# A change to a kernel

A Trainium2 kernel in raw Bass. Each change is traced through the code before it is run; then its result is given, and at the end why.

## The inputs

From the reference program:

~~~python
kernel_name = 'mk_sandwich_d1_jaxref_r8_119b2f'
~~~

The reference program's inputs, by name, type and shape:

~~~text
L0_attn_x_bld: float32 [4, 1024, 128]
L0_attn_Wq: float32 [128, 16, 64]
L0_attn_Wkv_down: float32 [128, 32]
L0_attn_Wk_up: float32 [32, 16, 64]
L0_attn_Wv_up: float32 [32, 16, 64]
L0_attn_Wout: float32 [16, 64, 128]
L0_ffn_ln1_g: float32 [128]
L0_ffn_ln1_b: float32 [128]
L0_ffn_Wqkv: float32 [128, 384]
L0_ffn_Wproj: float32 [128, 128]
L0_ffn_ln2_g: float32 [128]
L0_ffn_ln2_b: float32 [128]
L0_ffn_Wgate: float32 [128, 8]
L0_ffn_W1: float32 [8, 128, 512]
L0_ffn_b1: float32 [8, 512]
L0_ffn_W2: float32 [8, 512, 128]
L0_ffn_b2: float32 [8, 128]
~~~

## The kernel

This version passes the check below. Parts that the changes do not touch are left out, as marked.

~~~python
from contextlib import ExitStack
import concourse.bass as bass
from concourse import mybir
F32 = mybir.dt.float32
F32R = mybir.dt.float32r
BF16 = mybir.dt.bfloat16
U32 = mybir.dt.uint32
ALU = mybir.AluOpType
ACT = mybir.ActivationFunctionType
AX = mybir.AxisListType
P = 128
BANK = 512
BATCH, SEQ, DIM = 4, 1024, 128
TOK = BATCH * SEQ
BLOCKS = TOK // P
SB = SEQ // P
# ... lines 17 to 19 left out
GROUP = 4
# ... lines 21 to 30 left out
RING = 4
# ... lines 32 to 35 left out
    def __init__(self, sem, start=0, per=0, short=0):
        self.sem, self.start, self.per, self.short = sem, start, per, short
# ... lines 38 to 55 left out
def norm_pieces(r):
    names = [("stats", 0), ("stats", 1), ("moments", 0), ("variance", 0), SPACE, SPACE, SPACE, ("root", 0)]
    names += [("newton", j) for j in range(5)] + [("apply", 0), ("apply", 1)]
    return [name and ("norm", (*name, r)) for name in names]
def norm_steps():
    return (norm_pieces(0) + [("norm", ("x1", 0, 0))] + norm_pieces(1) + norm_pieces(2)
            + [("norm", ("gain", 0, 2)), ("norm", ("gain", 1, 2))])
def post_steps():
    steps = [("turn x", 0), SPACE, SPACE, ("project", 0), ("project", 1), SPACE]
    steps = [step and ("post", step) for step in steps]
    steps += norm_pieces(0) + [("norm", ("gain", 0, 0)), ("norm", ("gain", 1, 0))]
# ... lines 67 to 84 left out
def shares(quads, items, places, sums):
    widths = [BANK - off for _, _, off in quads]
    costs = [TILE_COST + len(heads) * (qb + 1) * P for heads, qb in items]
    work = [2 * max(2 * P, widths[n]) + (4 if sums else 2) * widths[n - 1] + PLACE_COST
            for n in range(len(quads)) for _ in range(2)]
    due, done = [], 0
    for place in range(2 * len(quads)):
        part = min(1, sum(work[:place + 1]) / sum(work[:places]))
        while done < len(items) and sum(costs[:done + 1]) <= part * sum(costs) + TILE_COST:
# ... lines 94 to 96 left out
def pass_steps(layer, first, last):
    quads = [(c, kb, off) for c in range(CHUNKS) for kb, off in key_blocks(c)]
    steps, after = [], []
# ... lines 100 to 106 left out
    def finish(g, c):
        if layer.sums:
            return [(g, "inverse", (c, m), None) for m in range(CB)] + [(g, "scale", c, None)]
# ... lines 110 to 117 left out
    def aside(many):
        for _ in range(many):
# ... lines 120 to 165 left out
    if not first:
        kinds = [(kind, what) for _, kind, what, _ in steps]
# ... lines 168 to 173 left out
class Layer:
    def __init__(self, name, scale, sums, v_width, q_dmas, sem):
        self.scale, self.sums, self.turns, self.v_width, self.q_dmas = scale, sums, not sums, v_width, q_dmas
# ... lines 177 to 179 left out
        count = [sum(tiled(kind, what) for _, kind, what, _ in pass_steps(self, first, last))
# ... lines 181 to 198 left out
        self.stack_in = [sem(f"{name}_stack_in{r}") for r in range(RING)]
        self.max_in = [sem(f"{name}_max_in{r}") for r in range(RING)]
def build(nc, t, dump=None):
    with ExitStack() as ctx:
        tensors = {}
        def sb(name, shape, dt=F32, scope=ctx):
            tensors[name] = scope.enter_context(nc.sbuf_tensor(name, shape, dt))
            return tensors[name]
        def sem(name):
            return ctx.enter_context(nc.semaphore(name))
# ... lines 209 to 218 left out
        xn = sb("xn", [P, BLOCKS, DIM])
        stats = sb("stats", [P, SB, 6])
        mean_var = sb("mean_var", [P, SB, 2])
        var_eps = sb("var_eps", [P, SB])
        root = sb("root", [P, SB])
        rstd = sb("rstd", [P, SB])
        newton = sb("newton", [P, SB])
# ... lines 226 to 228 left out
        q_stack = sb("q_stack", [P, RING, GROUP, SEQ], F32R, both)
# ... lines 230 to 235 left out
        with ExitStack() as first:
            xn_t = sb("xn_t", [P, TOK], F32, first)
            k_stack1 = sb("k_stack1", [P, RING, SEQ], F32R, first)
            v_blocks1 = sb("v_blocks1", [P, RING, SB, LATENT], F32, first)
# ... lines 240 to 254 left out
        v_blocks2 = sb("v_blocks2", [P, RING, SB, GROUP, HD2 + 1], F32, second)
# ... lines 256 to 264 left out
        k_stack2 = sb("k_stack2", [P, RING, GROUP, SEQ], F32R, second)
# ... lines 266 to 272 left out
            assert taken <= SB * (BATCH - 1) * DIM
            return room[:, taken - columns:taken]
        def routing(columns):
            return cut(columns * EXPERTS).rearrange("p (n e) -> p n e", e=EXPERTS)
        turned = cut(SEQ)
        h2_rows = cut(SB * (DIM + 1)).rearrange("p (n d) -> p n d", n=SB)
        wproj, wgate = cut(DIM), cut(EXPERTS)
        rank, first_slot, r0 = (routing(SB) for _ in range(3))
        three, picks = routing(3 * SB), routing(3 * SB)
        gates, r1, r2 = (three[:, SB * k:SB * (k + 1), :] for k in range(3))
        chosen = [routing(SB) for _ in range(TOPK)]
        mask = routing(SB + 1)
        before = routing(1)
        row_value = cut(SB)
        picked = cut(3 * TOPK * SB).rearrange("p (k v n) -> p k v n", k=TOPK, v=3)
        slot_of, put_at = (cut(TOPK * SB).rearrange("p (k n) -> p k n", k=TOPK) for _ in range(2))
        put_at = put_at.bitcast(U32)
        attn = x[:, SB * (BATCH - 1):, :]
        affine2 = affine1
        last_part = ctx.enter_context(ExitStack())
        w1 = sb("w1", [P, 2, HIDDEN], F32, last_part)
        w2 = sb("w2", [P, 2, HIDDEN // P, DIM], F32, last_part)
        b1_rows = sb("b1_rows", [EXPERTS * HIDDEN // P, P], F32, last_part)
# ... lines 296 to 301 stand in the diff
        hidden = sb("hidden", [P, 2, HIDDEN // P, BANK], F32, last_part)
        expert_out = sb("expert_out", [P, 2, SB, DIM], F32, last_part)
        fetched = sb("fetched", [P, TOPK, BLOCKS, DIM], F32, last_part)
        x1_back = sb("x1_back", [P, BLOCKS, DIM], F32, last_part)
        x1_dram = nc.dram_tensor("x1_scratch", [BATCH, SEQ, DIM], F32).ap()
        q_dram = nc.dram_tensor("q_scratch", [BATCH, 2, HEADS, HD2, SEQ], F32).ap()
        k_dram = nc.dram_tensor("k_scratch", [BATCH, 2, HEADS, HD2, SEQ], F32).ap()
        slots_in = nc.dram_tensor("slots_in", [EXPERTS * CAPACITY, DIM + 1], F32).ap()
        token_out = nc.dram_tensor("token_out", [TOPK * TOK, DIM], F32).ap()
        def tokens(dram, b):
            return dram[b].rearrange("(n p) d -> p n d", p=P)
        def blocks_of(b):
            return slice(SB * b, SB * (b + 1))
        x_in = [sem(f"x_in{b}") for b in range(BATCH)]
        w_loaded, consts, ones_rows = sem("w_loaded"), sem("consts"), sem("ones_rows")
        sp_turn = sem("sp_turn")
        dve_step, dve_turn = sem("dve_step"), sem("dve_turn")
        var_ready, root_ready, normed = sem("var_ready"), sem("root_ready"), sem("normed")
        pre_ready, pre_done, high_written = sem("pre_ready"), sem("pre_done"), sem("high_written")
        stored = sem("stored")
        a1 = Layer("a1", KDIM ** -0.5, True, LATENT, 3 * GROUP + 2, sem)
        a2 = Layer("a2", HD2 ** -0.5, False, HD2 + 1, 9, sem)
        a1.k_stack, a1.v_blocks = k_stack1, v_blocks1
        a2.k_stack, a2.v_blocks = k_stack2, v_blocks2
        FIRST_TILES, PRE_TILES = 4 + 3, 4 + 3 * BATCH
        QUADS = 12
        A1_TILES, A2_TILES = a1.all_tiles, a2.all_tiles
        mid_tiles = []
        for b in range(BATCH + 1):
            if b < BATCH:
                mid_tiles += [("h", b, 0)] + [("qkv", b, k) for k in range(4)]
            if b:
                mid_tiles += [("qk", b - 1, w) for w in range(2)]
        x1_ready, x1_stored, h_ready = sem("x1_ready"), sem("x1_stored"), sem("h_ready")
        mid_loaded = sem("mid_loaded")
        mid_ready, mid_act, mid_dve = sem("mid_ready"), sem("mid_act"), sem("mid_dve")
        qk_drained, qk_turned, qk_rounded = sem("qk_drained"), sem("qk_turned"), sem("qk_rounded")
        qk_stored = sem("qk_stored")
        cleared = sem("cleared")
        v_ones, stack_cleared = sem("v_ones"), sem("stack_cleared")
        late_loaded, b1_loaded = sem("late_loaded"), sem("b1_loaded")
        h2_ready, exp_in, exp_out, mask_ready = sem("h2_ready"), sem("exp_in"), sem("exp_out"), sem("mask_ready")
        zeroed, ids_ready, scattered, pool_turn = sem("zeroed"), sem("ids_ready"), sem("scattered"), sem("pool_turn")
        w_in2 = [sem(f"expert_w{k}") for k in range(2)]
        e_in = [sem(f"expert_in{k}") for k in range(2)]
        e_turned, e_turned_done = sem("expert_turned"), sem("expert_turned_done")
        hid_ready, hid_done, out_ready = sem("hidden_ready"), sem("hidden_done"), sem("out_ready")
# ... lines 349 to 354 stand in the diff
        block = ctx.enter_context(nc.Block())
        def passes(eng, do):
            do(0, True, False)
            with eng.Fori(1, BATCH - 1) as i:
                do(i, False, False)
            do(BATCH - 1, False, True)
        @block.gpsimd
        def _(pool):
            pool.memset(ident[:], 0.0).then_inc(consts, 1)
            pool.memset(late_key[:], 0.0).then_inc(consts, 1)
            pool.memset(upper[:], 1.0).then_inc(consts, 1)
            pool.memset(ones[:], 1.0).then_inc(consts, 1)
            pool.iota(token_no[:], [[P, SB]], base=1, channel_multiplier=1,
                      allow_small_or_imprecise_dtypes=True).then_inc(consts, 1)
            pool.wait_ge(consts, 5)
            pool.affine_select(out=ident[:], in_=ident[:], compare_op=ALU.not_equal, fill=1.0, base=0,
                               pattern=[[-1, P]], channel_multiplier=1).then_inc(consts, 1)
            diagonal = late_key[:, SEQ - P:]
            pool.affine_select(out=diagonal, in_=diagonal, compare_op=ALU.is_ge, fill=MASKED, base=0,
                               pattern=[[-1, P]], channel_multiplier=1).then_inc(consts, 1)
            pool.affine_select(out=upper[:], in_=upper[:], compare_op=ALU.is_ge, fill=0.0,
                               base=0, pattern=[[1, P]], channel_multiplier=-1).then_inc(consts, 1)
            pool.wait_ge(consts, 8)
            pool.memset(latent[STACK:P, :].bitcast(F32), 1.0).then_inc(ones_rows, 1)
            def mask(a):
                probs_ready = Tally(a.probs_ready, 2, UNITS * GROUPS)
                def slots(i, first, last):
                    probs_ready.turn(i)
                    for g, kind, what, quad in pass_steps(a, first, last):
# ... lines 384 to 387 left out
                        (c, kb, off), _ = what
                        exps = probs_ready.next(GROUP)
                        if kb >= CB * c:
                            pool.wait_ge(a.probs_ready, exps)
                            pool.sem_inc(a.mask_turn, 1)
                            part = probs[:, GROUP * (quad % 2):GROUP * (quad % 2 + 1), off:off + P]
                            pool.affine_select(out=part, in_=part, compare_op=ALU.is_ge, fill=0.0, base=0,
                                               pattern=[[0, GROUP], [1, P]], channel_multiplier=-1).then_inc(a.masked, 1)
                passes(pool, slots)
            def scatter(k, m, b):
                if m == 0:
                    pool.wait_ge(zeroed, 16 * 9)
                    pool.wait_ge(ids_ready, TOPK * b + k + 1)
                    pool.sem_inc(pool_turn, 1)
                pool.indirect_dma_start(
                    out=slots_in, out_offset=bass.IndirectOffsetOnAxis(ap=put_at[:, k, m:m + 1], axis=0),
                    in_=h2_rows[:, m, :], in_offset=None, bounds_check=EXPERTS * CAPACITY - 1,
                    oob_is_err=False).then_inc(scattered, 16)
            mask(a1)
            pool.wait_ge(a1.tile_done, 2 + A1_TILES)
            for rows in (slice(LATENT, 2 * LATENT), slice(2 * LATENT, P)):
                pool.memset(q_stack[rows].rearrange("p r h q -> p (r h q)").bitcast(F32), 0.0).then_inc(stack_cleared, 1)
            pool.wait_ge(qk_stored, 16 * 4 * BATCH)
            pool.wait_ge(stack_cleared, 2)
            for r in (2, 3):
                pool.memset(k_stack2[:, r].rearrange("p h q -> p (h q)").bitcast(F32), 1.0).then_inc(stack_cleared, 1)
            mask(a2)
            for kind, what in filter(None, post_steps()):
                if kind == "post" and what[0] == "scatter":
                    scatter(*what[1], BATCH - 1)
            for e in range(EXPERTS):
                pool.wait_ge(out_done, e + 1)
                for m in range(SB):
                    pool.indirect_dma_start(
# ... lines 422 to 427 stand in the diff
                sp.dma_start(x[:, blocks_of(b), :], tokens(t["x"], b)).then_inc(x_in[b], 16)
                if b == 0:
                    sp.dma_start(wq_raw, t["wq"].rearrange("d h k -> d (h k)")).then_inc(w_loaded, 16)
                    sp.dma_start(wk_raw, t["wk"].rearrange("c h k -> c (h k)")).then_inc(w_loaded, 16)
                    sp.dma_start(wv_raw, t["wv"].rearrange("c h k -> c (h k)")).then_inc(w_loaded, 16)
                    sp.dma_start(wout_raw, t["wout"].rearrange("(g two) k o -> (two k) g o", two=2)).then_inc(w_loaded, 16)
                    for r in range(3):
                        sp.dma_start(down3[:, r, :], t["wdown"]).then_inc(w_loaded, 16)
            for k, name in enumerate(("ln1_g", "ln1_b")):
                sp.dma_start(affine1[:, k, :], t[name].partition_broadcast(P)).then_inc(w_loaded, 16)
            def max_rows_in(a, r):
                for part in range(2):
                    n = GROUP * SB
                    sp.dma_start(q_stack[STACK + part:STACK + part + 1, r, :, :].bitcast(F32)
                                 .rearrange("p h (n q) -> p (h n) q", q=P),
                                 max_rows[n * part:n * (part + 1), :].bitcast(F32)).then_inc(a.max_in[r], 16)
            def store_x1(b):
                sp.wait_ge(x1_ready, SB * b + SB)
                sp.sem_inc(sp_turn, 1)
                sp.dma_start(x1_dram[bass.ds(b, 1)].rearrange("one (n p) d -> p (one n) d", p=P),
                             x[:, bass.ds(b * SB, SB), :]).then_inc(x1_stored, 16)
            def slots_of(a, stack_in):
# ... lines 450 to 464 left out
                def slots(i, first, last):
                    tile_done.turn(i, first)
                    at = -1
                    for g, kind, what, _ in pass_steps(a, first, last):
# ... lines 469 to 475 left out
                        if kind == "max rows":
                            sp.wait_ge(a.tile_done, done)
                            max_rows_in(a, (g + 1) % RING)
                            if first and not a.queries:
                                zero_slots(g)
                        elif a.queries and kind == "norm" and what[0] == "x1":
# ... lines 482 to 484 left out
            def stack_in1(g, b):
                done = a1.stack_in[g]
                for j in range(GROUP):
                    rows = slice(LATENT * j, LATENT * (j + 1))
                    for part, src in enumerate((q_high, q_high, q_low)):
                        sp.dma_start(q_stack[LATENT * part:LATENT * (part + 1), g, j, :].bitcast(F32),
# ... lines 491 to 494 left out
            def stack_in2(g, b):
                done = a2.stack_in[g]
                sp.wait_ge(qk_stored, 16 * 4 * BATCH)
                heads = slice(GROUP * g, GROUP * (g + 1))
                for part in range(4):
                    rows = slice(HD2 * part, HD2 * (part + 1))
                    for stack, dram, low in ((q_stack, q_dram, part // 2), (k_stack2, k_dram, part % 2)):
# ... lines 502 to 504 left out
            def zero_slots(r):
                rows, columns = q_stack[STACK - 64:STACK, r], GROUP * SEQ
                for dram in (slots_in, token_out):
                    part = dram.rearrange("s d -> (s d)")[64 * columns * r:64 * columns * (r + 1)]
                    sp.dma_start(part.rearrange("(p f) -> p f", p=64),
                                 rows.rearrange("p h q -> p (h q)").bitcast(F32)).then_inc(zeroed, 16)
                if r == 0:
                    rest = slots_in.rearrange("s d -> (s d)")[64 * columns * RING:].rearrange("(p f) -> p f", p=64)
                    sp.dma_start(rest, rows[:, 0, 0:EXPERTS * CAPACITY // 64].bitcast(F32)).then_inc(zeroed, 16)
            def router_in():
                sp.dma_start(wproj, t["wproj"]).then_inc(late_loaded, 16)
                sp.dma_start(wgate, t["wgate"]).then_inc(late_loaded, 16)
                for k, name in enumerate(("ln2_g", "ln2_b")):
                    sp.dma_start(affine2[:, k, :], t[name].partition_broadcast(P)).then_inc(late_loaded, 16)
            sp.wait_ge(pre_done, FIRST_TILES)
            sp.wait_ge(ones_rows, 1)
            slots_of(a1, stack_in1)
            sp.wait_ge(a1.tile_done, 2 + A1_TILES)
            sp.dma_start(wqkv[:], t["wqkv"]).then_inc(mid_loaded, 16)
            for k, name in enumerate(("rope_cos", "rope_sin")):
                sp.dma_start(rope[:, k, :, :], t[name].rearrange("(n p) j -> p n j", p=P)).then_inc(mid_loaded, 16)
            store_x1(BATCH - 1)
            for b in range(BATCH):
                for w, dram in enumerate((q_dram, k_dram)):
                    sp.wait_ge(mid_dve, 2 * b + w + 1)
                    for low, src in enumerate((qk_high, qk_low)):
                        sp.dma_start(dram[b, low].rearrange("h c q -> (h c) q"),
                                     src[:, w, :].bitcast(F32)).then_inc(qk_stored, 16)
            sp.wait_ge(qk_stored, 16 * 4 * BATCH)
            sp.wait_ge(stack_cleared, 6)
            sp.wait_ge(v_ones, 1)
            slots_of(a2, stack_in2)
            sp.wait_ge(a2.tile_done, 2 + A2_TILES)
            sp.wait_ge(zeroed, 16 * 9)
            sp.dma_start(b1_rows[:], t["b1"].rearrange("e (f p) -> (e f) p", p=P)).then_inc(b1_loaded, 16)
            def weights_in(e, k):
                sp.dma_start(w1[:, k, :], t["w1"][e]).then_inc(w_in2[k], 16)
                sp.dma_start(w2[:, k, :, :], t["w2"][e].rearrange("(f p) d -> p f d", p=P)).then_inc(w_in2[k], 16)
                sp.dma_start(b2[:, k, :], t["b2"][e].partition_broadcast(P)).then_inc(w_in2[k], 16)
            def expert_rows_in(e, k):
                sp.dma_start(expert_in[:, k, :, :],
                             slots_in[CAPACITY * e:CAPACITY * (e + 1), :].rearrange("(n p) d -> p n d", p=P)
                             ).then_inc(e_in[k], 16)
            weights_in(0, 0)
            weights_in(1, 1)
            sp.wait_ge(scattered, 16 * TOPK * BLOCKS)
            expert_rows_in(0, 0)
            expert_rows_in(1, 1)
            for b in range(BATCH):
                sp.dma_start(x1_back[:, blocks_of(b), :], tokens(x1_dram, b)).then_inc(x1_loaded, 16)
            for e in range(EXPERTS - 2):
                sp.wait_ge(out_done, e + 1)
                weights_in(e + 2, e % 2)
                expert_rows_in(e + 2, e % 2)
            for k in range(2):
                sp.wait_ge(out_stored[k], 16 * SB * EXPERTS // 2)
            for b in range(BATCH):
                for k in range(TOPK):
                    at = TOK * k + SEQ * b
                    sp.dma_start(fetched[:, k, blocks_of(b), :],
                                 token_out[at:at + SEQ, :].rearrange("(n p) d -> p n d", p=P)).then_inc(fetched_in[b], 16)
            for b in range(BATCH):
                sp.wait_ge(final_ready, SB * (b + 1))
                sp.dma_start(tokens(t["out"], b), x[:, blocks_of(b), :]).then_inc(stored, 16)
# ... lines 569 to 572 left out
        def _(act):
# ... lines 574 to 611 left out
            def exponentials(a):
# ... lines 613 to 618 left out
                def slots(i, first, last):
# ... lines 620 to 623 left out
                    for g, kind, what, quad in pass_steps(a, first, last):
                        if kind == "score":
# ... lines 626 to 630 left out
                            act.activation(probs[:, u % 8, off:], score_ps[:, u % 2, off:], ACT.Exp,
                                           scale=a.scale).then_inc(a.probs_ready, 1)
# ... lines 633 to 640 left out
                        elif kind == "norm" and what[0] == "root":
# ... lines 642 to 647 left out
            def rounded(b):
                if b:
                    act.wait_ge(qk_stored, 16 * 4 * b)
# ... lines 651 to 668 left out
                    for two in range(2):
                        last = copy(v_tokens[:, SB * b + 2 * m + two, :, 0:HD2],
                                    tile[:, two, 2 * DIM:3 * DIM].rearrange("p (h c) -> p h c", c=HD2))
                    last.then_inc(mid_act, 1)
                    if b == 0 and m % 2:
                        square_root()
                if b:
                    rounded(b - 1)
            rounded(BATCH - 1)
            exponentials(a2)
            square_root()
            gate_exp(BATCH - 1)
            act.wait_ge(b1_turned, 1)
            for e in range(EXPERTS):
                act.wait_ge(w_in2[e % 2], 48 * (e // 2 + 1))
                for c in range(2):
                    for f in range(HIDDEN // P):
                        unit = 8 * e + 4 * c + f
                        act.wait_ge(hid_ready, unit + 1)
                        if f == 0 and 2 * e + c >= 2:
                            act.wait_ge(out_ready, 2 * e + c - 1)
                        act.activation(hidden[:, c, f, :], score_ps[:, unit % 2, :], ACT.Gelu,
# ... lines 691 to 696 stand in the diff
            pe.wait_ge(w_loaded, 16 * 9)
            for g in range(8):
                last = pe.transpose(tile_ps[:, 0, P * g:P * (g + 1)], wq_raw[:, P * g:P * (g + 1)], ident[:])
            last.then_inc(pre_ready, 1)
            for w, raw in enumerate((wk_raw, wv_raw)):
                for g in range(8):
                    at = (8 * w + g) * LATENT
                    last = pe.transpose(tile_ps[:, 1, at:at + LATENT], raw[:, P * g:P * (g + 1)], ident[0:LATENT, 0:LATENT])
            last.then_inc(pre_ready, 1)
            pe.wait_ge(pre_done, 2)
            for h in range(HEADS):
                k = slice(KDIM * (h % 2), KDIM * (h % 2 + 1))
                col = BANK * (h % 2) + LATENT * (h // 2)
                last = pe.matmul(tile_ps[:, 0, col:col + LATENT], wq_t[k, h // 2, :], wkv_t[k, 0, h // 2, :],
                                 start=True, stop=True)
            last.then_inc(pre_ready, 1)
            for h in range(HEADS):
                k = slice(KDIM * (h % 2), KDIM * (h % 2 + 1))
                j, g = h % GROUP, h // GROUP
                col = BANK * (h % 2) + P * g
                last = pe.matmul(tile_ps[LATENT * j:LATENT * (j + 1), 1, col:col + P],
                                 wkv_t[k, 1, h // 2, :], wout_raw[k, h // 2, :], start=True, stop=True)
            last.then_inc(pre_ready, 1)
            def latents(b, n):
                pe.wait_ge(normed, SB * (b + 1))
                pe.wait_ge(pre_done, n - 1)
                for m in range(SB):
                    last = pe.transpose(tile_ps[:, n % 2, P * m:P * (m + 1)], xn[:, SB * b + m, :], ident[:])
# ... lines 725 to 745 left out
            def attention(a):
# ... lines 747 to 787 left out
                def values(r, c, kb, off, quad, ready):
                    r %= RING
# ... lines 790 to 833 left out
                def slots(i, first, last):
# ... lines 835 to 837 left out
                    for g, kind, what, quad in pass_steps(a, first, last):
# ... lines 839 to 841 left out
                        if g > at:
                            if not (last and g == 3):
                                pe.wait_ge(a.stack_in[(g + 1) % RING], 16 * a.q_dmas * (i + (1 if g < 3 else 2)))
# ... lines 845 to 848 left out
                        elif kind == "max":
                            max_scores((g + 1) % RING, *what)
# ... lines 851 to 892 left out
                if not a.queries:
                    for kind, what in filter(None, post_steps()):
# ... lines 895 to 974 left out
        def _(dve):
# ... lines 976 to 980 left out
            def caught():
                dve.wait_ge(dve_step, chain.base + chain.n)
            def link(ins):
                mark(ins)
                caught()
            def norm_piece(piece, j, src, out):
                half = range(CB * j, CB * (j + 1))
                if piece == "stats":
                    if j == 0:
                        dve.sem_inc(dve_turn, 1)
                    for n in half:
                        ins = dve.bn_stats(stats[:, n, :], src[:, n, :])
                    if j == 1:
                        mark(ins)
                elif piece == "moments":
                    caught()
                    dve.sem_inc(dve_turn, 1)
                    for n in range(SB):
                        ins = dve.bn_aggr(mean_var[:, n, :], stats[:, n, :])
                    mark(ins)
                elif piece == "variance":
                    caught()
                    dve.tensor_scalar(var_eps[:], mean_var[:, :, 1], EPS, None, ALU.add).then_inc(var_ready, 1)
                elif piece == "newton":
                    if j == 0:
                        dve.wait_ge(root_ready, norms.next())
                        mark(dve.reciprocal(rstd[:], root[:]))
                        return
                    caught()
                    if j == 1:
                        mark(dve.tensor_tensor(newton[:], rstd[:], rstd[:], ALU.mult))
                    elif j == 2:
                        mark(dve.tensor_tensor(newton[:], newton[:], var_eps[:], ALU.mult))
                    elif j == 3:
                        mark(dve.tensor_scalar(newton[:], newton[:], -0.5, 1.5, ALU.mult, ALU.add))
                    elif j == 4:
                        mark(dve.tensor_tensor(rstd[:], rstd[:], newton[:], ALU.mult))
                elif piece == "apply":
                    if j == 0:
                        caught()
                    for n in half:
                        ins = dve.tensor_scalar(out[:, n, :], src[:, n, :], mean_var[:, n, 0:1], rstd[:, n:n + 1],
                                                ALU.subtract, ALU.mult)
                    if j == 1:
                        mark(ins)
            def norm(src, b, out):
                for _, (piece, j, _) in filter(None, norm_pieces(0)):
                    norm_piece(piece, j, src[:, blocks_of(b), :], out[:, blocks_of(b), :])
                caught()
            def gain_piece(j, part, vectors, signal):
                caught()
                ins = dve.tensor_tensor(part, part, vectors[:, j, :].unsqueeze(1).broadcast_to([P, SB, DIM]),
                                        (ALU.mult, ALU.add)[j])
# ... lines 1034 to 1037 left out
            def mid_norm(what, b):
                piece, j, r = what
                part = bass.ds(b * SB, SB)
                if piece == "stats" and j == 0 and r == 1:
                    dve.wait_ge(x1_ready, SB * b + SB)
                if piece == "stats" and j == 0 and r == 2:
                    caught()
                if piece == "apply" and j == 0 and r == 2:
                    dve.wait_ge(x1_stored, 16 * b + 16)
                if piece == "gain":
                    gain_piece(j, x[:, part, :], affine1, h_ready)
                elif piece == "x1":
                    caught()
                    dve.tensor_tensor(x[:, part, :], x[:, part, :], xn[:, part, :], ALU.add).then_inc(x1_ready, SB)
                else:
                    norm_piece(piece, j, (xn, x, xn)[r][:, part, :], (xn, xn, x)[r][:, part, :])
            link(dve.memset(max_parts[:].rearrange("p a b -> p (a b)").bitcast(F32), 0.0))
            def first_norm(b):
                dve.wait_ge(x_in[b], 16)
                norm(x, b, xn)
# ... lines 1058 to 1074 left out
            def attention(a):
# ... lines 1076 to 1096 left out
                def max_scores(heads, qb):
# ... lines 1098 to 1100 left out
                    for at, h in enumerate(heads):
                        row = tile[:, BANK * at:BANK * at + keys]
                        ins = dve.tensor_tensor_reduce(row, row, late_key[:, SEQ - keys:], 1.0, MASKED, ALU.add, ALU.max,
                                                       max_of[:, h, qb:qb + 1])
                    ins.then_inc(a.tile_done, 1)
                def max_to_rows(last_use):
                    dve.wait_ge(a.tile_done, tile_done.base + tile_done.n)
                    flat = max_of[:].rearrange("p h n -> p (h n)")
                    dve.tensor_scalar(max_parts[:, 0, :], flat, -1.0, None, ALU.mult).then_inc(a.high_ready, 1)
                    dve.wait_ge(a.high_ready, high_ready.next())
                    dve.scalar_tensor_tensor(out=max_parts[:, 1, :], in0=flat, scalar=-1.0, in1=max_parts[:, 0, :].bitcast(F32),
                                             op0=ALU.mult, op1=ALU.subtract).then_inc(a.parts_ready, 1)
# ... lines 1113 to 1116 left out
                def inverse(c, m):
                    part = sum_inv[:, P * m:P * (m + 1)]
                    if m == 0:
                        dve.wait_ge(a.chunk_free, chunk_free.next())
                    ins = dve.reciprocal(part, part)
                    if m == CB - 1:
                        ins.then_inc(a.inverted, 1)
                def scale(g, c):
                    dve.wait_ge(a.inverted, inverted.next())
                    part = attended[:, g, BANK * c:BANK * (c + 1)]
                    dve.tensor_tensor(part, part, sum_inv[:], ALU.mult).then_inc(a.inverse_ready, 1)
                def turn(g, c):
# ... lines 1129 to 1133 left out
                    for m in range(CB):
                        ins = dve.tensor_tensor(out[:, m, :].rearrange("p (h v) -> p h v", h=GROUP), tile[:, m, :, 0:HD2],
                                                turn_inv[:, m, :, :].broadcast_to([P, GROUP, HD2]), ALU.mult)
# ... lines 1137 to 1150 left out
                def slots(i, first, last):
# ... lines 1152 to 1156 left out
                    for g, kind, what, quad in pass_steps(a, first, last):
                        if kind == "queries":
                            queries((a.stack_in[(g + 2) % RING], 16 * a.q_dmas * (i + (1 if g < 2 else 2))))
# ... lines 1160 to 1165 left out
                        elif kind == "scale":
                            scale(g % GROUPS, what)
                        elif kind == "turn":
                            turn(g % GROUPS, what)
                        elif kind == "norm" and a.queries:
# ... lines 1171 to 1173 left out
                        elif kind == "norm":
# ... lines 1175 to 1177 left out
                        elif kind == "project":
                            tile = next_tile()
                            half, back = what
                            dve.tensor_copy(xn[:, bass.ds((i + back) * SB + CB * half, CB), :],
                                            tile[:, 0:BANK].rearrange("p (n o) -> p n o", o=DIM)).then_inc(a.tile_done, 1)
                    if first and not a.queries:
# ... lines 1184 to 1187 left out
                        link(dve.memset(before, 0.0))
# ... lines 1189 to 1193 left out
                def post_norm(piece, j, _, b):
                    out = h2_rows[:, :, 0:DIM]
                    if piece == "stats" and j == 0:
                        dve.wait_ge(a.tile_done, tile_done.here())
                    if piece == "apply" and j == 0:
                        dve.wait_ge(scattered, 16 * TOPK * SB * b)
                    if piece == "gain":
                        gain_piece(j, out, affine2, h2_ready)
                    else:
                        norm_piece(piece, j, xn[:, bass.ds(b * SB, SB), :], out)
                def routing_step(name, j, b):
                    if name == "gates" and j == 0:
                        dve.wait_ge(exp_out, b + 1)
                        return dve.tensor_reduce(row_value, gates, AX.X, ALU.add)
                    caught()
                    if name == "gates":
                        if j == 1:
                            return dve.reciprocal(row_value, row_value)
                        return dve.tensor_tensor(gates, gates, wide(row_value), ALU.mult)
                    if name == "choose":
# ... lines 1214 to 1218 left out
                        if j == 2:
                            return dve.tensor_tensor(r2, r2, rank, ALU.mult)
# ... lines 1221 to 1223 left out
                    if name == "left":
                        if j == 0:
                            return dve.tensor_tensor(r1, gates, chosen[0], ALU.mult)
# ... lines 1227 to 1229 left out
                    if name == "number":
                        if j == 0:
                            return dve.tensor_scalar(r2, r1, float(CAPACITY), None, ALU.is_le)
                        return dve.tensor_tensor(r1, r1, first_slot, ALU.add)
                    if name == "place":
                        k = j // 2
                        kept = picked[:, :, 2, :]
                        if j < 2 * TOPK and j % 2 == 0:
                            of = chosen[k].unsqueeze(1).broadcast_to([P, 3, SB, EXPERTS])
                            return dve.tensor_tensor(picks.rearrange("p (v n) e -> p v n e", v=3), of,
                                                     three.rearrange("p (v n) e -> p v n e", v=3), ALU.mult)
                        if j < 2 * TOPK:
                            return dve.tensor_reduce(picked[:, k, :, :], picks.rearrange("p (v n) e -> p v n e", v=3), AX.X, ALU.add)
                        if j == 4:
                            dve.tensor_tensor(gate_of[:, :, bass.ds(b * SB, SB)], picked[:, :, 0, :], kept, ALU.mult)
                            return dve.tensor_tensor(slot_of, picked[:, :, 1, :], kept, ALU.mult)
                        if j == 5:
                            return dve.tensor_scalar(kept, kept, -float(EXPERTS * CAPACITY), float(EXPERTS * CAPACITY),
                                                     ALU.mult, ALU.add)
                        if j == 6:
                            return dve.tensor_tensor(slot_of, slot_of, kept, ALU.add)
                        return dve.tensor_copy(put_at, slot_of)
                def post(name, j, b):
# ... lines 1253 to 1256 left out
                    elif name == "project":
                        stream = xn[:, bass.ds(b * SB + CB * j, CB), :]
                        tile = tile[:, BANK * j:BANK * (j + 1)].rearrange("p (n o) -> p n o", o=DIM)
                        dve.tensor_tensor(stream, tile, stream, ALU.add).then_inc(a.tile_done, 1)
                    elif name == "logits":
                        logits = tile[:, 0:SB * EXPERTS].rearrange("p (n e) -> p n e", e=EXPERTS)
                        link(dve.tensor_reduce(row_value, logits, AX.X, ALU.max))
# ... lines 1264 to 1266 left out
                    elif name == "mask":
                        caught()
                        dve.tensor_tensor(mask[:, 0:SB, :], chosen[0], chosen[1], ALU.add).then_inc(mask_ready, 1)
                    elif name == "count":
                        counts = tile[:, 0:(SB + 1) * EXPERTS].rearrange("p (n e) -> p n e", e=EXPERTS)
                        link(dve.tensor_tensor(r1, counts[:, 0:SB, :], before.broadcast_to([P, SB, EXPERTS]), ALU.add))
                        dve.tensor_tensor(before, counts[:, SB:, :], before, ALU.add).then_inc(a.tile_done, 1)
                    elif name == "ids":
                        caught()
                        if j:
                            dve.wait_ge(scattered, 16 * SB * (TOPK * b + j))
                        ins = dve.tensor_scalar(h2_rows[:, :, DIM:DIM + 1], token_no[:].unsqueeze(2), float(TOK * j), None, ALU.add)
                        ins.then_inc(ids_ready, 1)
                        if j == TOPK - 1:
                            mark(dve.tensor_scalar(token_no[:], token_no[:], float(SEQ), None, ALU.add))
# ... lines 1282 to 1287 left out
                if not a.queries:
                    assert chain.n == POST_MARKS
                    for kind, what in filter(None, post_steps()):
                        if kind == "norm":
# ... lines 1292 to 1298 left out
            def rotate(b):
# ... lines 1300 to 1303 left out
                part_a, part_b = (rope_part[:, k, :, :].rearrange("p n (s j) -> p n s j", j=HD2 // 2) for k in range(2))
                t1, t2 = halves[0][:, :, :, 0, :], halves[0][:, :, :, 1, :]
                if b >= 2:
                    dve.wait_ge(mid_ready, mid_at("qk", b - 2, 1) + 1)
                dve.tensor_tensor(part_a, t1, cos, ALU.mult)
                link(dve.tensor_tensor(part_b, t2, sin, ALU.mult))
                link(dve.tensor_tensor(halves[1][:, :, :, 0, :], part_a, part_b, ALU.subtract))
                dve.tensor_tensor(part_a, t1, sin, ALU.mult)
                link(dve.tensor_tensor(part_b, t2, cos, ALU.mult))
                dve.tensor_tensor(halves[1][:, :, :, 1, :], part_a, part_b, ALU.add).then_inc(qk_turned, 1)
            def rest(b):
                if b:
                    dve.wait_ge(qk_stored, 16 * 4 * b)
                for w in range(2):
                    dve.wait_ge(qk_rounded, 2 * b + w + 1)
                    dve.tensor_tensor(qk_low[:, w, :], tile_ps[:, mid_at("qk", b, w) % 2, :],
                                      qk_high[:, w, :].bitcast(F32), ALU.subtract).then_inc(mid_dve, 1)
            for _, what in filter(None, norm_steps()):
                if what == ("apply", 0, 2):
                    dve.wait_ge(mid_loaded, 48)
                    rotate(0)
                mid_norm(what, BATCH - 1)
            for b in range(BATCH):
# ... lines 1327 to 1334 stand in the diff
            dve.wait_ge(cleared, 1)
            attention(a2)
            dve.wait_ge(b1_ready, 1)
            dve.tensor_copy(b1[:].rearrange("p e f -> p (e f)"), score_ps[:, 0, 0:EXPERTS * HIDDEN // P]).then_inc(b1_turned, 1)
            def expert_turned(e):
                dve.wait_ge(e_turned, e + 1)
                dve.tensor_copy(expert_in_t[:, e % 2, :], tile_ps[:, 0, :]).then_inc(e_turned_done, 1)
                number, past = expert_in[:, e % 2, :, DIM], sent_back[:, 0, :]
                link(dve.tensor_scalar(past, number, 0.5, float(2 * TOPK * TOK), ALU.is_lt, ALU.mult))
                link(dve.scalar_tensor_tensor(out=sent_back[:, 1, :], in0=number, scalar=-1.0, in1=past, op0=ALU.add, op1=ALU.add))
                link(dve.tensor_copy(out_at[:, e, :], sent_back[:, 1, :]))
            expert_turned(0)
            for e in range(EXPERTS):
                if e + 1 < EXPERTS:
                    if e:
                        dve.wait_ge(hid_ready, 8 * e)
                    expert_turned(e + 1)
                dve.wait_ge(out_ready, 2 * (e + 1))
                if e >= 2:
                    dve.wait_ge(out_stored[e % 2], 16 * SB * (e // 2))
# ... lines 1355 to 1361 stand in the diff
                    for n in range(SB * b, SB * (b + 1)):
# ... lines 1363 to 1371 stand in the diff
    angle = np.arange(SEQ, dtype=np.float32)[:, None] * freq
    return np.cos(angle).astype(np.float32), np.sin(angle).astype(np.float32)
_INS = {
    "x": "L0_attn_x_bld", "wq": "L0_attn_Wq", "wdown": "L0_attn_Wkv_down", "wk": "L0_attn_Wk_up",
    "wv": "L0_attn_Wv_up", "wout": "L0_attn_Wout", "ln1_g": "L0_ffn_ln1_g", "ln1_b": "L0_ffn_ln1_b",
    "wqkv": "L0_ffn_Wqkv", "wproj": "L0_ffn_Wproj", "ln2_g": "L0_ffn_ln2_g", "ln2_b": "L0_ffn_ln2_b",
    "wgate": "L0_ffn_Wgate", "w1": "L0_ffn_W1", "b1": "L0_ffn_b1", "w2": "L0_ffn_W2", "b2": "L0_ffn_b2",
}
def kernel(**inputs):
    import numpy as np
    import concourse.bacc as bacc
    from concourse.bass_utils import run_bass_kernel_spmd
    nc = bacc.Bacc("TRN2", target_bir_lowering=False, num_devices=1)
    arrays = {f"in_{k}": np.ascontiguousarray(inputs[name]) for k, name in _INS.items()}
    arrays["in_rope_cos"], arrays["in_rope_sin"] = rope_tables()
    t = {k[3:]: nc.dram_tensor(k, a.shape, F32, kind="ExternalInput").ap() for k, a in arrays.items()}
    t["out"] = nc.dram_tensor("out", [BATCH, SEQ, DIM], F32, kind="ExternalOutput").ap()
    build(nc, t)
    got = run_bass_kernel_spmd(nc, [arrays], core_ids=[0])
    return got.results[0]["out"]
~~~

## The check

Each version is built for the chip and then run in the instruction-level simulator with its race detector on. The run must end, and the outputs must be finite and agree with the reference within bounds. A version can fail by a data race, a semaphore race, a deadlock, NaN or inf, wrong values, a read of memory that it has not written, or a refusal by the build. The simulator fills memory that was never written with NaN and refuses most reads of bytes that still belong to an earlier tile. The race detector takes semaphore waits and drains, with what follows from them, as order. Queue order serves between TensorE's matmuls and transposes, except in the row-tile case below; on another engine it does not order a compute instruction's write after an earlier compute instruction's read, whatever the distance. It also counts as data races, when nothing orders them, two engines on one PSUM bank and 32-partition quadrant, reads included; two matmuls from different row tiles of one tiling mode into one bank and quadrant; and two Pool instructions in which different Q7 cores both read or both write the same 16 partitions, the cores being counted from each operand's start partition. A wait on an engine's compute instruction covers its earlier compute instructions. Most reads of SBUF or PSUM bytes last written under another tensor's name are refused, padding included.

## Change 1, to the kernel above

~~~diff
--- before.py
+++ after.py
@@ -296,6 +296,7 @@
         b1 = sb("b1", [P, EXPERTS, HIDDEN // P], F32, last_part)
         b2 = sb("b2", [P, 2, DIM], F32, last_part)
         expert_in = sb("expert_in", [P, 2, SB, DIM + 1], F32, last_part)
+        shift = sb("shift", [P, SB], F32, last_part)
         sent_back = sb("sent_back", [P, 2, SB], F32, last_part)
         out_at = sb("out_at", [P, EXPERTS, SB], U32, last_part)
         expert_in_t = sb("expert_in_t", [P, 2, CAPACITY], F32, last_part)
@@ -349,6 +350,7 @@
         out_done, out_stored = sem("out_done"), [sem(f"out_stored{k}") for k in range(2)]
         b1_ready, b1_turned = sem("b1_ready"), sem("b1_turned")
         fetched_in = [sem(f"fetched_in{b}") for b in range(BATCH)]
+        shift_ready, normed_last = sem("shift_ready"), sem("normed_last")
         x1_loaded, final_ready = sem("x1_loaded"), sem("final_ready")
         def mid_at(kind, b, k):
             return mid_tiles.index((kind, b, k))
@@ -422,6 +424,11 @@
                         out=token_out, out_offset=bass.IndirectOffsetOnAxis(ap=out_at[:, e, m:m + 1], axis=0),
                         in_=expert_out[:, e % 2, m, :], in_offset=None, bounds_check=TOPK * TOK - 1,
                         oob_is_err=False).then_inc(out_stored[e % 2], 16)
+            pool.wait_ge(x1_loaded, 16 * BATCH)
+            for b in range(BATCH):
+                part = blocks_of(b)
+                pool.wait_ge(normed_last, b + 1)
+                pool.tensor_tensor(x[:, part, :], x1_back[:, part, :], xn[:, part, :], ALU.add).then_inc(final_ready, SB)
         @block.sync
         def _(sp):
             for b in range(BATCH):
@@ -691,6 +698,11 @@
                                        bias=b1[:, e, f:f + 1]).then_inc(hid_done, 1)
             for b in range(BATCH):
                 square_root()
+                act.wait_ge(shift_ready, b + 1)
+                for n in range(SB):
+                    row = xn[:, SB * b + n, :]
+                    last = act.activation(row, row, ACT.Identity, bias=shift[:, n:n + 1], scale=rstd[:, n:n + 1])
+                last.then_inc(normed_last, 1)
         @block.tensor
         def _(pe):
             pe.wait_ge(consts, 8)
@@ -1327,8 +1339,6 @@
                 if b + 1 < BATCH:
                     rotate(b + 1)
                 rest(b)
-            dve.wait_ge(qk_stored, 16 * 4 * BATCH)
-            dve.wait_ge(stack_cleared, 2)
             for r in (0, 1):
                 dve.memset(k_stack2[:, r].rearrange("p h q -> p (h q)").bitcast(F32), 1.0).then_inc(stack_cleared, 1)
             dve.memset(value_ps[:], 0.0).then_inc(cleared, 1)
@@ -1355,7 +1365,6 @@
                 dve.wait_ge(w_in2[e % 2], 48 * (e // 2 + 1))
                 dve.tensor_tensor(expert_out[:, e % 2, :, :], tile_ps[:, 1, :].rearrange("p (n d) -> p n d", d=DIM),
                                   b2[:, e % 2, :].unsqueeze(1).broadcast_to([P, SB, DIM]), ALU.add).then_inc(out_done, 1)
-            dve.wait_ge(x1_loaded, 16 * BATCH)
             for b in range(BATCH):
                 dve.wait_ge(fetched_in[b], 32)
                 for k in range(TOPK):
@@ -1363,9 +1372,15 @@
                         ins = dve.scalar_tensor_tensor(out=xn[:, n, :], in0=fetched[:, k, n, :], scalar=gate_of[:, k, n:n + 1],
                                                        in1=xn[:, n, :], op0=ALU.mult, op1=ALU.add)
                     link(ins)
-                norm(xn, b, xn)
                 part = blocks_of(b)
-                dve.tensor_tensor(x[:, part, :], x1_back[:, part, :], xn[:, part, :], ALU.add).then_inc(final_ready, SB)
+                for _, (piece, j, _) in filter(None, norm_pieces(0)):
+                    if piece == "newton" and j == 0 and b:
+                        dve.wait_ge(normed_last, b)
+                    if piece != "apply":
+                        norm_piece(piece, j, xn[:, part, :], None)
+                caught()
+                link(dve.tensor_tensor(newton[:], mean_var[:, :, 0], rstd[:], ALU.mult))
+                dve.tensor_scalar(shift[:], newton[:], -1.0, None, ALU.mult).then_inc(shift_ready, 1)
 def rope_tables():
     import numpy as np
     freq = (1.0 / np.float32(10000.0) ** (np.arange(0, HD2, 2, dtype=np.float32) / np.float32(HD2))).astype(np.float32)
~~~

### Trace

1. Hunks in order.
   - `shift` [P, SB] F32 is added in `last_part` (32 bytes per partition).
   - Semaphores `shift_ready` and `normed_last` are added.
   - Pool gains a final loop writing `x` from `x1_back` and `xn`, incrementing `final_ready` by SB.
   - ACT gains eight in-place `Identity` activations per batch on `xn`, with `shift` and `rstd`.
   - DVE loses the `qk_stored` and `stack_cleared` waits before its `k_stack2` memsets for r = 0, 1.
   - DVE loses its `x1_loaded` wait.
   - DVE's final norm and add become the statistics, the Newton steps, a product into `newton`, and a write of `shift`.

2. New names. `shift` is written by `dve.tensor_scalar(shift[:], newton[:], -1.0, ...)` before any ACT read, and ACT waits `shift_ready >= b + 1`. Its [P, 1] slices are legal as bias, and `rstd[:, n:n + 1]` as scale. The affine gives `rstd*x - mean*rstd`, which is the former `(x - mean) * rstd`, so the arithmetic holds. The Trainium skill's ScalarE page gives `func(scale * in + bias)`, with per-partition pointers for both.

3. Does ACT read `xn` or `rstd` too early? For b = 0, DVE links the last gated sum, runs stats, moments and variance, and waits for ACT's root. Newton j = 4 marks `rstd`, `caught()` waits on it, the product into `newton` is linked, and then `shift` is written. `shift_ready` reaches 1 after all of these. ACT issues `square_root()` first, which answers `var_ready`, and then waits 1. There is no cycle: DVE needs the root before `shift`, and ACT gives the root before it waits.

4. Does DVE overwrite `rstd` or `shift` while ACT still reads them? For b = 1 the first rewrite of `rstd` is Newton j = 0, preceded by `dve.wait_ge(normed_last, b)` = 1. That increment is on the eighth activation of batch 0, and a wait on it covers the earlier seven. `newton` and `shift` are rewritten only after that point. For b = 3 the wait is 3, met after batch 2. The `newton` read by the `shift` instruction is covered too, since `normed_last` follows `shift_ready`. `mean_var` is read by the product, which `link` completes before the next moments. These places close.

5. Pool's last loop: `x1_loaded >= 64` covers all four loads into `x1_back`, and `normed_last >= b + 1` covers ACT's writes of `xn` for batch b. Operands are SBUF only, fp32, all on partitions 0 to 127, so each Q7 core stays on its own 16 partitions. The routing scratch appears to share `x`, but the line defining `room` is left out. DVE's routing work precedes `shift_ready`, and SP waited `scattered` at its full count before the `x1_back` loads, so Pool's `x1_loaded` wait also follows the scatters. `final_ready` gains SB = 8 per batch, matching SP's `SB * (b + 1)`. For b = 3 the total is 32, so the store is released.

6. The removed waits. DVE ends `rest(3)` with two `qk_low` writes incrementing `mid_dve` to 8. SP then issues the stores reading `qk_high` and `qk_low`. The DVE memsets of `k_stack2[:, 0]` and `k_stack2[:, 1]` now follow with no wait for those stores. `rest(3)` waited only `qk_stored >= 16*4*3 = 192`, while the final total is 256. Do slots 0 and 1 share bytes with `qk_high` or `qk_low`? Each slot is 4 * 1024 * 4 = 16 KiB, and Pool still waits for the full 256 before clearing slots 2 and 3, which suggests that this memory is reused. The allocations between `v_blocks2` and `k_stack2` are left out, so the overlap cannot be settled from the printed lines. If it exists, the memset races the last stores.

7. The other removed wait concerns the semaphore alone. Pool clears two row groups of `q_stack`, each with `.then_inc(stack_cleared, 1)`, then executes `pool.wait_ge(stack_cleared, 2)`. DVE increments the same semaphore once for r = 0 and once for r = 1. Before the change, DVE first waited `stack_cleared >= 2`, so values 1 and 2 could come only from Pool, and 3 to 6 from the later four memsets.

8. After the change, does another chain place Pool's two clears before DVE's increments? DVE's printed waits in the middle phase are `mid_loaded`, `x1_stored`, `qk_rounded`, `qk_stored >= 192` and `mid_ready`. Pool's two clears publish only through `stack_cleared`, and no printed wait of the middle phase other than Pool's own uses it there. SP's `stack_cleared >= 6` comes after its q and k stores, so it orders nothing for these memsets. `qk_stored` comes from SP's DMAs, which printed lines tie to `mid_dve`, not to Pool. Some middle-phase lines are left out, though the printed ones give no such chain.

9. By hand: Pool's first clear may be done (value 1) and the second still running. DVE finishes r = 0, giving 2. Pool's wait of 2 then passes with one Pool clear unfinished. With two DVE increments alone, the value 2 is also reached. The wait is thus met by different increments. The `qk_stored >= 256` wait in front of it does not order Pool's own clears. SP's later `stack_cleared >= 6` still needs all six, so it cannot substitute for Pool's order. The Trainium skill's GPSIMD page warns that consecutive Pool instructions are no barrier between cores, so program order does not settle Pool's wait either. Both Pool clears will usually finish long before, so the value need not go wrong, but the order is absent on every schedule.

10. Weighing. The tail rework closes through `normed_last`, `shift_ready` and `x1_loaded`. The fault lies in the removed waits. The semaphore fault follows from printed lines alone. The possible data race of the memset against the last `qk` stores rests on an unprinted layout and may be reported instead. The forecast is a semaphore race on `stack_cleared`, with the data race as the nearest alternative.

Verdict before the run: it fails with a semaphore race (chance of passing: 6 in 100).

### Result

The version failed with a semaphore race.

~~~text
SemaphoreRace: Pool (I-433) waits for semaphore $172 stack_cleared >= 2, which can be met by Pool (I-429) (incremented it to 1), Pool (I-430) (incremented it to 2) and also by DVE (I-17401) (incremented it to 3), DVE (I-17402) (incremented it to 4): on hardware the wait may pass after either.
~~~

## Trying a fix

Steps 7 to 9 found this: Pool I-433 waits `stack_cleared >= 2`, meant for Pool I-429 and I-430, while DVE I-17401 and I-17402 are unordered. Both removed waits return: `stack_cleared` for this race, `qk_stored` for step 6's likely overlap with the last q and k stores.

~~~diff
--- before.py
+++ after.py
@@ -1340,4 +1340,6 @@
                     rotate(b + 1)
                 rest(b)
+            dve.wait_ge(qk_stored, 16 * 4 * BATCH)
+            dve.wait_ge(stack_cleared, 2)
             for r in (0, 1):
                 dve.memset(k_stack2[:, r].rearrange("p h q -> p (h q)").bitcast(F32), 1.0).then_inc(stack_cleared, 1)
~~~

DVE's two increments now come after both Pool clears, which are the increments that Pool's wait counts, so they can no longer stand in for them. The stores reach 256 without these memsets, so no cycle appears. The total stays six. The remaining risk is a second fault in the reworked tail that the first one hid: its printed waits order `rstd`, `shift`, `xn` and `x`, but some helper lines are left out. Chance of passing: 89 in 100.

The patched version passed the check.

The run confirms that the race is gone with both waits restored and that the reworked tail passes; the patched version was not run on a chip. By the rule for a wait for at least a count, it is the `stack_cleared` wait that cures the fault. The `qk_stored` wait rests on a guess at left-out allocations, so it may be more order than needed. The patch gives up the earlier start of DVE's two `k_stack2` memsets, one part of the change.

## Why change 1 failed

The deciding rule is that an increment which a wait for at least a count did not count, and which can stand in for one that it counted, is safe only when it is ordered after the wait or after the increments that the wait counted. The message applies it to Pool's wait. Before the change, DVE's own `dve.wait_ge(stack_cleared, 2)` placed its increments after both of Pool's.

A chip's counter would likewise accept any two increments, so Pool's wait loses its meaning there. Harm to data is not run: SP's `stack_cleared >= 6` still demanded all six increments before the second layer's loads.

The trace in hindsight. Step 9 decided it, resting on step 7; both hold. Step 8's list of DVE's printed waits is incomplete: it omits `x1_ready`, `root_ready` and `dve_step`, none of which a printed line ties to Pool's clears. Step 10's "follows from printed lines alone" is too strong, since step 8 grants that middle-phase lines are left out. The first result settles step 8: the detector found no order that protects Pool's wait from DVE's increments. The patched version does not test step 6's overlap, because it restores the `qk_stored` wait together with the other. The patched version keeps the reworked tail of steps 2 to 5, which therefore passes the check.

To carry over. When a change removes a wait that stood before an engine's increments, check for each wait on the incremented semaphore that does not count them whether they are still ordered after that wait, or after the increments that it counts.
